# A change to a kernel

A Trainium2 kernel in raw Bass. Each change is traced through the code before it is run; then its result is given, and at the end why.

## The inputs

From the reference program:

~~~python
kernel_name = 'mk_cond_seq_d4_seqx_r8_4514a8'
~~~

The reference program's inputs, by name, type and shape:

~~~text
x: float32 [32, 128, 144]
cond_1152: float32 [32, 144]
L0_cond_w_mod: float32 [144, 864]
L0_cond_b_mod: float32 [864]
L0_cond_w_qkv: float32 [144, 432]
L0_cond_b_qkv: float32 [432]
L0_cond_g_q: float32 [9]
L0_cond_g_k: float32 [9]
L0_cond_w_proj: float32 [144, 144]
L0_cond_b_proj: float32 [144]
L0_cond_w1: float32 [144, 576]
L0_cond_b1: float32 [576]
L0_cond_w2: float32 [576, 144]
L0_cond_b2: float32 [144]
L1_cond_P: float32 [144, 64]
L1_cond_W: float32 [2016, 144]
L1_cond_b: float32 [2016]
L2_cond_W_qkv: float32 [144, 432]
L2_cond_b_qkv: float32 [432]
L2_cond_W_proj: float32 [144, 144]
L2_cond_b_proj: float32 [144]
L2_cond_W_fc1: float32 [144, 576]
L2_cond_b_fc1: float32 [576]
L2_cond_W_fc2: float32 [576, 144]
L2_cond_b_fc2: float32 [144]
L2_cond_W_ada: float32 [144, 864]
L2_cond_b_ada: float32 [864]
L3_cond_w_adaln: float32 [144, 864]
L3_cond_b_adaln: float32 [864]
L3_cond_w_qkv: float32 [144, 432]
L3_cond_b_qkv: float32 [432]
L3_cond_w_proj: float32 [144, 144]
L3_cond_b_proj: float32 [144]
L3_cond_w_gate: float32 [144, 4]
L3_cond_w1: float32 [4, 144, 576]
L3_cond_b1: float32 [4, 576]
L3_cond_w2: float32 [4, 576, 144]
L3_cond_b2: float32 [4, 144]
~~~

## The kernel

This version passes the check below. Parts that the changes do not touch are left out, as marked.

~~~python
from collections import deque
from contextlib import ExitStack
import numpy as np
import concourse.bass as bass
from concourse import mybir
F32 = mybir.dt.float32
F32R = mybir.dt.float32r
BF = mybir.dt.bfloat16
ALU = mybir.AluOpType
ACT = mybir.ActivationFunctionType
AX = mybir.AxisListType
B, T, C, NH, HD, FF, D = 32, 128, 144, 16, 9, 576, 64
G = 4
NG = B // G
# ... lines 15 to 18 left out
SGC = 144
LAY = (0, 2, 3)
NE = {0: 1, 2: 1, 3: 4}
# ... lines 22 to 24 left out
ROTS = {6: (0, 1), 7: (2, 3, 4, 5, 6, 7)}
X_PART = (0, 1, 2, 2, 3, 3, 3, 3)
PC = C + 4
SH_A, SC_A, G_A, SH_M, SC_M, G_M = range(6)
NQK, NVA, NT = 3, 4, 3
NGA = 3
KAT = 548
PIECES = []
for l_, part_, width_ in ((0, "q", 432), (0, "f", FCOLS[0]), (2, "q", 432), (2, "f", FCOLS[2]), (3, "q", 432),
                          (3, "f", FCOLS[3])):
    PIECES += [(l_, part_, c, min(SGC, width_ - c)) for c in range(0, width_, SGC)]
def last_piece(l, part):
    return max(j for j, p in enumerate(PIECES) if p[0] == l and p[1] == part)
def experts():
# ... lines 39 to 61 stand in the diff
def cols(x):
    return int(np.prod(x.shape[1:]))
class Probe:
    def __init__(self, name, steps):
        self.name, self.steps, self.step, self.pending, self.parts = name, steps, None, [], {}
    def walk(self):
        for self.step in self.steps:
            yield self.step
    def wait_ge(self, sem, value):
        self.pending.append((id(sem), value))
    def part(self, ns, table=None):
        if self.name == "pe" and self.step not in self.parts:
            ns += TURN
        p = Part(self.pending, ns, table)
        self.pending = []
        self.parts.setdefault(self.step, []).append(p)
        return p
# ... lines 79 to 81 left out
    def matmul(self, o, x, y, start, stop):
        n = cols(y)
        if y.dtype != F32:
            return self.part(15 + 0.43 * n if x.shape[0] > 32 else 36)
        if n <= 16:
            return self.part(300)
        return self.part(65 if cols(x) == 32 and x.shape[0] == 128 and n == 128 else 150 if x.shape[0] == 64 and n <= 128 else 8 + 1.67 * n)
    def transpose(self, o, x, y):
        return self.part(115)
# ... lines 91 to 93 left out
    def copy(self, o, x):
        return self.lane(cols(o))
# ... lines 96 to 101 left out
    def tensor_tensor(self, o, x, y, op):
        return self.part(400 + 157 * cols(o)) if op == ALU.pow else self.lane(cols(o))
    def tensor_scalar(self, o, x, s1, s2, op0, op1=None):
        if self.name == "pool":
            return self.part(460 + 1.55 * cols(o))
        return self.lane(cols(o), 0 if isinstance(s1, float) or cols(o) < 32 else 80)
# ... lines 108 to 111 left out
    def tensor_reduce(self, o, x, axis, op, negate=False):
        return self.lane(cols(x))
    def reciprocal(self, o, x):
        return self.part(60 + 6.4 * cols(o))
    def bn_stats(self, o, x):
        return self.lane(cols(x))
# ... lines 118 to 127 stand in the diff
    engines = list(probes)
    made, maker, total, parts = set(), {}, {}, {}
    for e in engines:
        parts[e] = {s: p for s, p in probes[e].parts.items() if s is not None}
        for s, ps in parts[e].items():
            for p in ps:
                for sem, by in p.signals:
# ... lines 135 to 156 left out
                todo.setdefault(s, set()).add(e)
    idle = {kind: deque(numbers) for kind, numbers in BANKS.items()}
    held, bank, before, last = {}, {}, {}, {}
    doing, running, loaded = {e: None for e in engines}, {e: False for e in engines}, "exp"
# ... lines 161 to 167 stand in the diff
        c = freed_by(*s)
        own = {sem for e in engines for x in (s, c) for p in parts[e].get(x, ()) for sem, _ in p.signals}
        return all(met([x for x in p.waits if x[0] not in own]) for e in ("act", "dve") for p in parts[e].get(c, ()))
    def could(e, s):
        if s[0] in MIXED and mixed[e][0] != s or not met(parts[e][s][0].waits):
# ... lines 173 to 179 stand in the diff
        return all(place[q[0]] - place[s] > START["lend"] for q in (heads["pe"]["s1"], heads["pe"]["s2"]) if q)
    def begin(e):
        ready = [q[0] for q in heads[e].values() if q and could(e, q[0])]
        if not ready:
            return False
        late = lambda s: START["switch"] if parts[e][s][0].table not in (None, "dma", loaded) else 0.0
        s = min(ready, key=lambda s: place[s] + late(s))
        heads[e][s[0]].popleft()
        if s[0] in MIXED:
            mixed[e].popleft()
# ... lines 190 to 204 stand in the diff
        if running[e]:
            return
        if doing[e] is None and not begin(e):
            if e == "pe" and gap is None and (idle["S"] or idle["B"]):
                gap = now, (idle["S"] or idle["B"])[-1]
            return
        if e == "pe":
            if gap is not None and doing[e][1] == 0:
                hums = int((now - gap[0] - HUM[1]) / HUM[0] / slow)
                work.append((gap[0], gap[0] + hums * HUM[0] * slow))
                for _ in range(hums):
                    use = "hum", (len(lists[e]),)
                    lists[e].insert(-1, use)
                    bank[use], before[use] = (gap[1],), {last[gap[1]]} if gap[1] in last else set()
            gap = None
# ... lines 220 to 223 left out
        ns = p.ns
        if p.table in ("exp", "gelu") and p.table != loaded:
            ns, loaded = ns + LOAD, p.table
# ... lines 227 to 246 left out
    while events:
        first = min(events)
        events.remove(first)
        now, _, e, signal = first
        if signal:
# ... lines 252 to 259 stand in the diff
                doing[e] = None
                if s in todo:
                    todo[s].discard(e)
                    if not todo[s]:
                        for use in held.pop(s, ()):
                            for b in bank[use]:
                                idle["S" if b in BANKS["S"] else "B"].append(b)
                                last[b] = use
        if not events or min(events)[0] > now:
            for e in engines:
# ... lines 270 to 309 stand in the diff
            put(p + PAIR[stage][l], stage, u)
        for stage in ("xt", "xe"):
            for k in range(2):
# ... lines 313 to 320 left out
    for m in range(NM):
# ... lines 322 to 324 left out
        for stage in ("mln", "mxh", "mxs") + (("rt",) if l == 2 else ()):
# ... lines 326 to 329 left out
        ne = NE[LAY[l]]
# ... lines 331 to 342 left out
        if m in ROTS:
            for k, r in enumerate(ROTS[m]):
# ... lines 345 to 350 left out
                put(s + 0.52, "rr", r)
                put(s + 0.58, "rw", r)
                for t in range(2):
# ... lines 354 to 363 stand in the diff
        put(s + 0.06, "qc", k)
        put(s + START["q1"], "q1", k)
        put(s + START["q2"], "q2", k)
    s = START["qr"] + START["qr step"] * D
    for k, stage in enumerate(("qm", "qv", "qg")):
# ... lines 369 to 386 left out
class Waits:
    def __init__(self, engine):
        self.engine, self.met = engine, {}
    def wait_ge(self, sem, value):
        if value > self.met.get(sem, 0) or isinstance(self.engine, Probe):
# ... lines 392 to 398 stand in the diff
    return name, PER.get(name, 1) * i + k + 1
def program(nc, a, out):
    SEM.clear()
    st = ExitStack()
    with st:
        def sb(name, shape, dt=F32):
            return st.enter_context(nc.sbuf_tensor("s_" + name, shape, dt))
        def pst(name, shape, dt=F32):
            return st.enter_context(nc.psum_tensor("p_" + name, shape, dt))
        X = sb("X", [128, B, C])
        eye = sb("eye", [128, 128])
        ltm = sb("ltm", [128, 64])
        half = sb("half", [128, 32])
        halfp = sb("halfp", [128, 1])
        WQ, WF, wp, packC, packP, w2, b1 = {}, {}, {}, {}, {}, {}, {}
# ... lines 414 to 425 left out
        with ExitStack() as early:
            def eb(name, shape):
                return early.enter_context(nc.sbuf_tensor("s_" + name, shape, F32))
            SC = eb("SC", [128, NPAIR, 2, D])
# ... lines 430 to 432 left out
            HS = eb("HS", [128, NPAIR, D])
            CS2 = eb("CS2", [128, 32, HD])
            MRS = [eb(f"MRS{i}", [32, 4, 80]) for i in range(2)]
            condT1, condT2 = eb("cT1", [128, B]), eb("cT2", [17, B])
            ex1, ex2 = eb("ex1", [128, B]), eb("ex2", [16, B])
            sT1, sT2 = eb("sT1", [128, B]), eb("sT2", [17, B])
            eye2, gqk = eb("eye2", [128, 64]), eb("gqk", [128, 32, HD])
            U1, U2, UT = eb("U1", [128, 128]), eb("U2", [16, 128]), eb("UT", [128, C])
            T1, SH, TAU, WY = eb("T1", [64, C]), eb("SH", [64, D]), eb("TAU", [64, D]), eb("WY", [64, 8, D])
            VS, sc, JK, JS, JW = eb("VS", [64, C]), eb("scq", [64, 16]), eb("JK", [64, C]), eb("JS", [64, C]), eb("JW", [128, 16])
            V1, V2, YB = eb("V1", [128, D]), eb("V2", [16, D]), eb("YB", [64, 2, D])
            WE = eb("WM1", [128, 864]), eb("WM2", [17, 864])
            ZT, WZ = RW1
# ... lines 446 to 448 left out
        packC[3] = sb("pC3", [128, 4 * 725])
# ... lines 450 to 454 left out
        SG, SGS = sb("SG", [128, 2, SGC]), sb("SGS", [80, 2, SGC])
# ... lines 456 to 458 left out
        VA = [sb(f"VA{i}", [128, NH, 32]) for i in range(NVA)]
        KT = [sb(f"KT{i}", [128, 4, 128], F32R) for i in range(NT)]
        QT = [sb(f"QT{i}", [128, 4, 128], F32R) for i in range(NT)]
# ... lines 462 to 467 left out
        OT = [sb(f"OT{i}", [128, 512]) for i in range(2)]
# ... lines 469 to 476 left out
        FM = (sb("FM1", [128, 512]), sb("FM2", [80, 512]))
# ... lines 478 to 481 left out
        H = [sb(f"H{i}", [128, 5, 512]) for i in range(2)]
        MA = [CQ[i][:].rearrange("p a b -> p (a b)").rearrange("p (n c) -> p n c", n=2) for i in range(2)]
        rt, rw, rt3 = sb("rt", [128, 8, 16]), sb("rw", [128, 2, 16]), sb("rt3", [128, 2, 64])
        WM = [(Pm[0][:, 0:1024], Pm[0][0:17, 1024:2048]), (WE[0][:, :], WE[1][:, :])]
        MR = [H[0][0:32, 2 * i:2 * i + 2, :].rearrange("p a b -> p (a b)") for i in range(2)]
        MODS = {0: (WM[0], MR[0], MRS[0]), 2: (WM[1], MR[1], MRS[1]), 3: (WM[1], MR[1], MRS[1])}
        SB = [pst("S0", [128, 2048])]
        BK = [pst(f"B{i}", [128, 512]) for i in range(4)]
        vsc = nc.dram_tensor("vscratch", (B, 4096), F32, kind="Internal").ap()
        gsc = {l: nc.dram_tensor(f"gates{l}", (B, 2, C), F32, kind="Internal").ap() for l in LAY}
# ... lines 492 to 499 left out
        place = order()
        early_end = at("re", NG - 1, 1)
        def over(stage, i):
# ... lines 503 to 547 left out
            if stage == "e6":
                return [at("e6v", i[0])]
            if stage == "e7":
# ... lines 551 to 566 stand in the diff
        def both(n, stride, first):
            v = QK[n % NQK][:, 0:2 * stride].rearrange("p (w x) -> p w x", w=2)[:, :, first:first + 512]
            return v.rearrange("p w (h s) -> p w h s", s=32)
# ... lines 570 to 581 left out
        def sync_program(e):
# ... lines 583 to 585 left out
            e.dma_start(eye[:], a["eye"]).then_inc(SEM["d_first"], 16)
            for l in (0,):
                e.dma_start(MODS[l][0][0][:, 0:864], a[f"mod{l}"][0:128]).then_inc(SEM[f"d_mod{l}"], 16)
                e.dma_start(MODS[l][0][1][:, 0:864], a[f"mod{l}"][128:145]).then_inc(SEM[f"d_mod{l}"], 16)
            xr = a["x"].rearrange("b t c -> t b c")
            e.dma_start(X[:, 0:G, :], xr[:, 0:G, :]).then_inc(SEM["d_x0"], 16)
            e.dma_start(half[:], a["half"]).then_inc(SEM["d_small"], 16)
# ... lines 593 to 636 stand in the diff
                    w.wait_ge(f"d_gs{l}", 16)
                    if n >= NGA:
                        w.wait_ge(*at("xa", n - NGA))
                    e.dma_start(GA[n % NGA][:], gsc[l][n % B:n % B + 1, 0, :].to_broadcast([128, C])).then_inc(SEM[f"d_ga{n % NGA}"], 16)
                elif stage == "md":
                    n = i[0]
                    w.wait_ge(*at("me", n))
# ... lines 644 to 646 left out
                elif stage == "gm":
                    m, hf = i
# ... lines 649 to 676 left out
        def gpsimd_program(e):
# ... lines 678 to 696 left out
            for stage, i in steps["pool"]:
# ... lines 698 to 726 left out
                    e.tensor_tensor(VEM[:, 1, :], VEM[:, 0, :], half[:, 0:G], ALU.pow).then_inc(SEM["mlp"], 1)
                elif stage == "de":
                    m, x, hf = i
# ... lines 730 to 741 left out
        def scalar_program(e):
# ... lines 743 to 746 left out
            def modulate(l, f, b, dst1, dst2, bk, s1, v1, s2, v2):
                w.wait_ge(*at("mod_ok", LAY.index(l)))
                if l == 0:
                    e.activation(dst1, bk[:, 0:128], ACT.Identity, bias=MT1[l][:, f, b:b + 1],
                                 scale=MT1[l][:, f + 1, b:b + 1]).then_inc(SEM[s1], 1)
                else:
                    w.wait_ge(s1, v1)
# ... lines 754 to 769 stand in the diff
                    k, r = j % 2, slice(c0, c0 + c)
                    W_ = (WQ if part == "q" else WF)[l]
                    w.wait_ge(f"d_sg{k}", 32 * (j // 2 + 1))
                    if l == 0 and part == "q" and c0 < 2 * C:
# ... lines 774 to 779 stand in the diff
                    n = i[0]
                    u, k, l, b = n // 2, n % 2, LAY[n // B], n % B
                    w.wait_ge(*at("xt", n))
# ... lines 783 to 835 left out
                elif stage == "me":
# ... lines 837 to 840 left out
                    e.copy(MS[n % 2][:, :], bank["mt", i][0:2 * NH, 0:128]).then_inc(SEM["me"], 1)
                elif stage == "ex":
                    n = i[0]
                    w.wait_ge(*at("s2", n))
# ... lines 845 to 851 stand in the diff
                    w.wait_ge(*at("pv", n))
                    if n >= 2:
                        w.wait_ge(*at("ot", n - 2))
                    e.copy(OT[n % 2][:], bank["pv", i][:, :]).then_inc(SEM["oe"], 1)
# ... lines 856 to 883 left out
                elif stage == "rt":
# ... lines 885 to 887 left out
                    e.activation(rt[:, 3, :], rt[:, 2, :], ACT.Exp).then_inc(SEM["rta"], 1)
                elif stage == "ue":
                    m, x, c = i
                    l, k = LAY[m // NG], HIDX[m, x]
                    n = 128 if c < 4 else 64
                    w.wait_ge(*at("up", k, c))
# ... lines 894 to 899 stand in the diff
                    w.wait_ge(f"d_pc{l}", 16)
                    e.activation(H[k % 2][0:n, c, :], bank["up", i][0:n, :], ACT.Gelu_apprx_tanh,
                                 bias=b1[l][0:n, 5 * x + c:5 * x + c + 1]).then_inc(SEM["ge"], 1)
# ... lines 903 to 915 left out
                elif stage == "rw":
# ... lines 917 to 920 left out
                    for t in range(2):
                        half_of = lambda x: x[64 * t:64 * t + 64, :].rearrange("p (a b) -> p a b", a=4)[:, t:4:2, :]
                        ins = e.copy(half_of(WZ), half_of(bank["rr", i]))
# ... lines 924 to 957 left out
                elif stage == "sq":
                    k, n = i
                    w.wait_ge(*at("sq", k, n))
                    bv = bank["sq", i][:, :].rearrange("p (a b) -> p a b", a=4)
                    e.mul(SC[:, 4 * n:4 * n + 4, 1, :], bv[:, :, 0:64], -2.0).then_inc(SEM["sqc"], 1)
        def vector_program(e):
            w = Waits(e)
            chain = [0]
            def link(ins):
                chain[0] += 1
                ins.then_inc(SEM["dseq"], 1)
            def after():
                w.wait_ge("dseq", chain[0])
# ... lines 971 to 985 left out
                e.tensor_tensor(sT[0:n, :], ex[0:n, :], cT[0:n, :], ALU.mult).then_inc(SEM["sil"], 1)
            def stats(bs, ST, MV, VE, done):
# ... lines 988 to 993 left out
                e.tensor_scalar(VE[:, 0, :], MV[:, :, 1], EPS, None, ALU.add).then_inc(SEM[done], 1)
            def normal(bs, MV, VE, XH, done):
                for k, b in enumerate(bs):
# ... lines 997 to 1009 stand in the diff
                        if q == 3:
# ... lines 1011 to 1044 stand in the diff
                        SEM["wl"], 1)
                elif stage == "ln":
                    u = i[0]
                    l, b = LAY[2 * u // B], 2 * u % B
# ... lines 1049 to 1067 left out
                    e.tensor_scalar(FA[0][:, 128 * k:128 * k + 128], bank["xt", i][:, 0:128], MT1[l][:, 1, b:b + 1],
                                    MT1[l][:, 0, b:b + 1], ALU.mult, ALU.add).then_inc(SEM["xe1v"], 1)
# ... lines 1070 to 1087 left out
                    e.tensor_scalar(s[:, 2, :], s[:, 0, :], 1.0 / HD, EPS, ALU.mult, ALU.add).then_inc(SEM["n1"], 1)
# ... lines 1089 to 1097 left out
                    e.tensor_tensor(CQ[n % 2][:, 0:NH, :], CQ[n % 2][:, 0:NH, :], gqk[:, 0:NH, :], ALU.mult).then_inc(SEM["n2"], 1)
# ... lines 1099 to 1106 left out
                    e.tensor_tensor(low_parts(n), src, high_parts(n).bitcast(F32), ALU.subtract).then_inc(SEM["r1"], 1)
# ... lines 1108 to 1112 left out
                    e.tensor_copy(QT[n % NT][:], bank["qt", i][:, :].rearrange("p (j t) -> p j t", j=4)).then_inc(
                        SEM["qev"], 1)
# ... lines 1115 to 1119 left out
                    e.tensor_reduce(MX[n % 2][:, :], bank["s1", i][:, :].rearrange("p (h k) -> p h k", h=NH), AX.X, ALU.max,
                                    negate=True).then_inc(SEM["mx"], 1)
# ... lines 1122 to 1129 left out
                    e.tensor_tensor(q[:, NH:2 * NH], f[:, :], q[:, 0:NH].bitcast(F32), ALU.subtract).then_inc(SEM["mq"], 1)
# ... lines 1131 to 1144 left out
                    e.tensor_tensor(GA[n % NGA][:], bank["pj", i][:, 0:C], GA[n % NGA][:], ALU.mult).then_inc(SEM["py"], 1)
# ... lines 1146 to 1172 left out
                    e.tensor_scalar(FM[0][:, 128 * k:128 * k + 128], bank["mxt", i][:, 0:128], MT1[l][:, 3, b:b + 1],
                                    MT1[l][:, 2, b:b + 1], ALU.mult, ALU.add).then_inc(SEM["mxe1v"], 1)
# ... lines 1175 to 1189 left out
                    e.tensor_copy(R(0), bank["rt", i][:, 0:16]).then_inc(SEM["rtv"], 1)
# ... lines 1191 to 1217 left out
                    e.tensor_tensor(W2, R2(5), rt[:, 7, 0:4].unsqueeze(2).to_broadcast([128, 4, 4]), ALU.mult).then_inc(SEM["rtv"], 1)
# ... lines 1219 to 1225 left out
                        e.tensor_tensor(GM[hf][:], yv, GM[hf][:], ALU.mult).then_inc(SEM["de"], 1)
# ... lines 1227 to 1242 left out
                            e.tensor_tensor(GM[hf][:], MA[hf], GM[hf][:], ALU.mult).then_inc(SEM["de"], 1)
# ... lines 1244 to 1266 left out
                    e.tensor_scalar(sc[:, 2:3], VS[:, 0:1], 0.0, 2.0, ALU.is_ge, ALU.mult).then_inc(SEM["q1"], 1)
# ... lines 1268 to 1295 left out
                    e.tensor_tensor(GO[:, :, :], bank["qg", i][0:64, 0:64].unsqueeze(1).to_broadcast([64, 6, D]), WY[:, 0:6, :],
                                    ALU.mult).then_inc(SEM["wyd"], 1)
                elif stage == "qz":
                    w.wait_ge(*at("wyt", 3 + 2 * i[0]))
                    e.tensor_tensor(TB[:, :, :], TB[:, :, :], bank["qz", i][0:64, 0:128].rearrange("p (a b) -> p a b", a=2),
                                    ALU.add).then_inc(SEM["wyd"], 1)
# ... lines 1302 to 1312 left out
                    e.tensor_tensor(HS[:, r, :], HS[:, r, :], bank["e3", i][:, 0:256].rearrange("p (a b) -> p a b", a=4),
                                    ALU.subtract).then_inc(SEM["e3v"], 1)
# ... lines 1315 to 1338 left out
                    e.tensor_tensor(HS[:, r, :], SC[:, r, 0, :], bank["e7", i][:, 0:256].rearrange("p (a b) -> p a b", a=4),
                                    ALU.subtract).then_inc(SEM["e7v"], 1)
                    w.wait_ge(*at("e7v", n))
                    e.tensor_copy(SC[:, r, 0, :], HS[:, r, :]).then_inc(SEM["sqb"], 1)
                elif stage == "sq":
# ... lines 1344 to 1346 left out
                    bv = bank["sq", i][:, :].rearrange("p (a b) -> p a b", a=4)
# ... lines 1348 to 1354 left out
        def tensor_program(e):
            w = Waits(e)
            w.wait_ge("d_first", 48)
            def take(stage, i):
                for f in bank_free[stage, i]:
                    w.wait_ge(*f)
                return bank[stage, i]
# ... lines 1362 to 1366 left out
            def turn(n, part, bk):
                for j in range(4):
                    c = KAT * part + 128 * j
                    r = e.transpose(bk[:, 128 * j:128 * j + 128], QK[n % NQK][:, c:c + 128].bitcast(F32), eye[:, :])
                return r
            for stage, i in steps["pe"]:
# ... lines 1373 to 1396 stand in the diff
                    bk = take(stage, i)
                    w.wait_ge(*at("xh", u, k))
                    w.wait_ge(*at("xhp", u, k))
                    e.transpose(bk[:, 0:128], XHA[:, k, 0:128], eye[:, :])
                    e.transpose(bk[0:80, 128:256], XHA[:, k, 128:208], eye[:, :]).then_inc(SEM["xt"], 1)
# ... lines 1402 to 1418 left out
                elif stage == "s1":
# ... lines 1420 to 1423 left out
                    for h in range(NH):
                        j, r = divmod(h, 4)
                        c, q = 512 * r + 128 * j, slice(32 * r, 32 * r + 27)
                        ins = e.matmul(bk[:, c:c + 128], QT[n % NT][q, j, :], KT[n % NT][q, j, :], start=True, stop=True)
# ... lines 1428 to 1433 left out
                elif stage == "s2":
# ... lines 1435 to 1437 left out
                    for h in range(NH):
                        j, r = divmod(h, 4)
                        c, q = 512 * r + 128 * j, slice(32 * r, 32 * r + 29)
                        ins = e.matmul(bk[:, c:c + 128], KT[n % NT][q, j, :], QT[n % NT][q, j, :], start=True, stop=True)
# ... lines 1442 to 1632 left out
        programs = {"sp": sync_program, "pool": gpsimd_program, "act": scalar_program, "dve": vector_program, "pe": tensor_program}
# ... lines 1634 to 1637 left out
        steps, banks, before = plan(probes, place, [id(SEM["dseq"])])
        for use, k in banks.items():
# ... lines 1640 to 1658 left out
        wm, bm, wq, bq, wp, bp, w1, b1, w2, b2 = (g[pre + n] for n in ns)
# ... lines 1660 to 1666 left out
        ms = np.zeros((80, m.shape[1]), f)
# ... lines 1668 to 1671 left out
        proj = np.zeros((201, C + 4), f)
# ... lines 1673 to 1718 left out
~~~

## The check

Each version is built for the chip and then run in the instruction-level simulator with its race detector on. The run must end, and the outputs must be finite and agree with the reference within bounds. A version can fail by a data race, a semaphore race, a deadlock, NaN or inf, wrong values, a read of memory that it has not written, or a refusal by the build. The simulator fills memory that was never written with NaN and refuses most reads of bytes that still belong to an earlier tile.

## Change 1, to the kernel above

~~~diff
--- before.py
+++ after.py
@@ -39,23 +39,21 @@
     return [(m, x) for m in range(NM) for x in range(NE[LAY[m // NG]])]
 EXPERTS = experts()
 HIDX = {mx: k for k, mx in enumerate(EXPERTS)}
-FREED = {"xt": "xe", "qt": "qe", "kt": "ke", "mt": "me", "pv": "oe", "ot": "on", "nt": "ne", "pj": "py", "mxt": "mxe",
+FREED = {"ma": "mc", "mo": "mv", "xt": "xe", "qt": "qe", "kt": "ke", "mt": "me", "pv": "oe", "ot": "on", "nt": "ne", "pj": "py", "mxt": "mxe",
          "up": "ue", "dn": "de", "rxt": "rxe", "ru": "rz", "rr": "rw", "rv": "re", "qb": "qc", "s1": "mx", "s2": "ex"}
-IN_PLACE = ("mod", "rt", "qv", "qg", "qx", "qz", "qw", "qu", "e1", "e3", "e5", "e6", "e7", "sq")
+IN_PLACE = ("rt", "qv", "qg", "qx", "qz", "qw", "qu", "e1", "e3", "e5", "e6", "e7", "sq")
 BANKS = {"S": range(0, 4), "B": range(4, 8)}
 def freed_by(stage, i):
     if stage == "qkv":
         return "v" if i[0] < B else "r1", i
     return FREED[stage], i
-def uses(step):
-    return 2 if step[0] == "mod" else 1
 def bank_kind(stage):
     if stage in ("s1", "s2"):
         return "S"
     return "B" if stage in FREED or stage == "qkv" or stage in IN_PLACE else None
 class Part:
     def __init__(self, waits, ns, table):
-        self.waits, self.ns, self.table, self.signals = waits, ns, table, []
+        self.waits, self.ns, self.table, self.signals, self.size = waits, ns, table, [], 0
     def then_inc(self, sem, by):
         self.signals.append((id(sem), by))
         return self
@@ -118,10 +116,13 @@
     def bn_aggr(self, o, x):
         return self.lane(cols(o))
     def dma_start(self, o, x):
-        return self.part(600, "dma")
-MIXED = ("mod", "wt", "rt")
+        p = self.part(550, "dma")
+        p.size = 4 * int(np.prod(o.shape))
+        return p
+MIXED = ("rt",)
 HOP = {"pe": 240, "act": 145, "dve": 130, "pool": 100, "sp": 60}
-LAND, LOAD, TURN = 2200, 1300, 60
+LAND, LOAD, TURN = 2000, 1300, 60
+RATE = 170
 WINDOW, SLOW_BELOW, FAST_ABOVE = 3413, 0.6, 0.95
 HUM = 220, 250
 def plan(probes, place, ignored):
@@ -161,7 +162,7 @@
     lists = {e: [] for e in engines}
     events, count, now = [], 0, 0.0
     work, slow, window = deque(), 2, WINDOW
-    gap = None
+    gap, queue = None, 0.0
     def met(waits):
         return all(value.get(sem, 0) >= v for sem, v in waits)
     def reader_ready(s):
@@ -173,7 +174,7 @@
             return False
         kind = bank_kind(s[0]) if e == "pe" else None
         if kind:
-            enough = len(idle["B"]) >= uses(s) or uses(s) == 1 and idle["S"] and lendable(s) if kind == "B" else len(idle["S"]) == 4
+            enough = idle["B"] or idle["S"] and lendable(s) if kind == "B" else len(idle["S"]) == 4
             return enough and (s[0] in IN_PLACE or s[0] == "qkv" or reader_ready(s))
         return True
     def lendable(s):
@@ -190,15 +191,14 @@
         lists[e].append(s)
         doing[e] = s, 0
         kind = bank_kind(s[0]) if e == "pe" else None
-        for k in range(uses(s) if kind else 0):
-            use = (s[0], s[1] + (k,)) if s[0] == "mod" else s
+        if kind:
             if kind == "S":
-                bank[use] = tuple(idle["S"])
+                bank[s] = tuple(idle["S"])
                 idle["S"].clear()
             else:
-                bank[use] = (idle["B"] or idle["S"]).popleft(),
-            before[use] = {last[b] for b in bank[use] if b in last}
-            held.setdefault(s if s[0] in IN_PLACE else freed_by(*s), []).append(use)
+                bank[s] = (idle["B"] or idle["S"]).popleft(),
+            before[s] = {last[b] for b in bank[s] if b in last}
+            held.setdefault(s if s[0] in IN_PLACE else freed_by(*s), []).append(s)
         return True
     def advance(e):
         nonlocal count, loaded, gap
@@ -252,8 +252,10 @@
             value[signal[0]] = value.get(signal[0], 0) + signal[1]
         else:
             s, k = doing[e]
+            if e == "sp":
+                queue = max(queue, now) + parts[e][s][k].size / RATE
             for x in parts[e][s][k].signals:
-                events.append((now + (LAND if parts[e][s][k].table == "dma" else HOP[e]), count, e, x))
+                events.append(((queue + LAND if e == "sp" else now + HOP[e]), count, e, x))
                 count += 1
             running[e], doing[e] = False, (s, k + 1)
             if k + 1 == len(parts[e][s]):
@@ -270,40 +272,54 @@
                 advance(e)
     assert not any(q for e in engines for q in heads[e].values()), [(e, doing[e]) for e in engines]
     return lists, bank, before
-PAIR = {"ln": (1.014, -3.858, -0.236), "xh": (-2.659, -2.746, -0.062), "xt0": (-2.083, -2.124, -1.416),
-        "xe0": (-2.918, -0.992, 0.702), "xt1": (-1.801, -1.377, -0.008), "xe1": (-2.522, -0.864, 1.614),
-        "xs": (-1.335, 2.902, 0.958)}
-TILE = {"qkv": (-0.92, -1.078, -0.617), "v": (-1.27, 0.267, -1.49), "n1": (-0.619, 3.926, 3.577), "n2": (-0.11, -0.652, 0.734),
-        "h1": (-1.068, -1.883, -3.041), "r1": (0.16, -0.461, -0.383), "qt": (0.3, 0.272, 0.045), "qe": (-0.001, 0.197, 1.774),
-        "kt": (0.605, 0.528, 0.464), "ke": (0.935, 0.922, -0.755), "mq": (1.138, 0.31, -0.039), "mt": (1.014, 0.835, -0.489),
-        "me": (1.254, -0.639, -1.337), "pv": (1.631, 1.455, -0.268), "oe": (2.313, 0.357, 0.037), "ga": (-2.151, -4.374, 3.241),
-        "ot": (2.003, -1.227, 1.978), "on": (2.191, -2.17, -1.643), "nt": (2.168, 1.628, 0.934), "ne": (2.096, -0.056, -1.281),
-        "pj": (2.962, 0.267, -1.273), "py": (2.988, 2.056, 3.446), "s1": (0.372, -0.251, 1.365), "mx": (0.402, -0.747, 2.097),
-        "s2": (1.131, 0.47, 2.057), "ex": (-1.592, 6.762, 11.356), "md": (1.18, 5.952, 7.434)}
-GROUP = {"mln": (-0.067, -0.658, 0.637), "mxh": (-1.126, 0.008, 0.204), "mxt": (1.041, 0.145, 0.708),
-         "mxe": (1.517, -0.86, -3.394), "mxs": (-1.492, -7.438, -11.689), "rt": (-10.765, -5.108, -22.617)}
-EXPERT = {"up": (1.671, -3.152, 1.262), "ue": (7.714, 1.255, 3.871), "gm": (-0.409, 5.259, 0.683), "dn": (2.438, 3.817, 3.089),
-          "de": (2.828, 3.639, 3.124)}
-STEP = {"mxt": (0.602, 0.809, 0.08), "up": (0.046, 0.699, 0.057), "dn": (0.52, 0.583, 0.716), "expert": (0.789, 0.445, 0.845)}
-START = {"layer 2": 4.649, "layer 3": 5.44, "mlp": (2.593, 2.669, 3.215), "mlp last": (2.674, 2.455, 2.102),
-         "mlp step": (4.102, 2.369, 3.882), "rot": 3.568, "rot step": 0.682, "qr": 0.055, "qr step": 0.484, "e1": -5.965,
-         "e1 step": 0.627, "e2": -0.287, "e3": -1.749, "e5": 2.713, "e6": 2.951, "sq": 6.444, "sq step": 1.461, "q1": 0.631,
-         "q2": -3.187, "switch": 3.613, "lend": 0.485}
+PAIR = {"ln": (-2.659, -2.832, -2.422), "xh": (-1.946, -2.233, -1.716), "xt0": (-1.721, -2.071, -1.418),
+        "xe0": (-1.703, -2.011, -1.346), "xt1": (-1.616, -2.071, -1.34), "xe1": (-1.478, -1.971, -1.178),
+        "xs": (-1.396, -1.873, -1.149)}
+TILE = {"qkv": (-0.95, -0.837, -0.363), "v": (-0.812, -0.715, -0.741), "n1": (-0.8, 0.113, 0.087), "n2": (-0.05, 0.113, 0.087),
+        "h1": (-0.138, -0.888, -0.914), "r1": (0.12, -0.63, -0.656), "qt": (0.36, 0.36, 0.334), "qe": (0.42, 0.42, 0.394),
+        "kt": (0.44, 0.44, 0.437), "ke": (0.5, 0.52, 0.497), "mq": (0.95, 0.92, 0.924), "mt": (1.08, 1.05, 1.069),
+        "me": (1.15, 1.151, 1.139), "pv": (1.755, 1.616, 1.534), "oe": (1.956, 1.716, 1.634), "ga": (0.5, 0.626, 0.5),
+        "ot": (2.096, 2.016, 1.748), "on": (2.197, 1.976, 1.834), "nt": (2.297, 2.055, 1.986), "ne": (2.357, 2.115, 2.046),
+        "pj": (2.436, 2.235, 2.336), "py": (2.516, 1.657, 1.758), "s1": (0.62, 0.64, 0.617), "mx": (0.68, 0.7, 0.677),
+        "s2": (1.249, 1.25, 1.239), "ex": (1.309, 1.31, 1.284), "md": (1.18, 1.181, 1.169)}
+GROUP = {"mln": (0, 0, 0), "mxh": (0.218, 0.218, 0.061), "mxt": (0.4, 0.4, 0.4), "mxe": (0.385, 0.48, 0.48),
+         "mxs": (0.967, -0.09, 0.138), "rt": (1.179, 1.384, 1.564)}
+EXPERT = {"up": (1.2, 1.202, 1.2), "ue": (1.288, 1.3, 1.253), "gm": (0.485, 0.819, 0.453), "dn": (2.467, 2.493, 2.635),
+          "de": (2.493, 2.566, 2.664)}
+STEP = {"mxt": (0.12, 0.209, 0.205), "up": (0.18, 0.18, 0.201), "dn": (0.45, 0.346, 0.541), "expert": (1, 0.829, 1)}
+START = {"layer 2": 4.5, "layer 3": 4.519, "mlp": (2.6, 2.6, 2.6), "mlp last": (2.6, 2.6, 2.6), "mlp step": (3, 3, 4), "rot": 3.4,
+         "rot step": 0.7, "qr": 0.1, "qr step": 0.48, "e1": -7, "e1 step": 0.373, "e2": -2.5, "e3": 1, "e5": 2, "e6": 3, "sq": 7,
+         "sq step": 1.435, "q1": 0.456, "q2": 0.26, "switch": 0.3, "lend": 0.3, "mod 0": -9, "mod 2": 2, "mod 3": 3, "gates": 0.2,
+         "piece": 0.4, "wq 0": -8.5, "wf 0": 0.5, "wf step": 0.3, "wq 2": 6, "wf 2": 2.4, "wq 3": 1.5, "x": -8.5, "x step": 0.4}
 def order():
     at = []
     def put(pos, stage, *i):
         at.append((pos, len(at), stage, i))
     def n_pos(n):
         return n + (0.0, START["layer 2"], START["layer 3"])[n // B]
-    put(-9.0, "mod", 0)
-    for j in range(last_piece(0, "q") + 1):
-        put(-8.5 + 0.1 * j, "wt", j)
-    for j in range(last_piece(0, "q") + 1, last_piece(0, "f") + 1):
-        put(0.5 + 0.3 * (j - 3), "wt", j)
-    put(2.0, "mod", 2)
-    put(3.0, "mod", 3)
-    for j in range(last_piece(0, "f") + 1, last_piece(2, "q") + 1):
-        put(6.0 + 0.3 * (j - 8), "wt", j)
+    for l in LAY:
+        s = START[f"mod {l}"]
+        put(s - 1.5, "mw", l)
+        for hf in range(2):
+            put(s + 0.1 * hf, "ma", l, hf)
+            put(s + 0.1 * hf + 0.05, "mc", l, hf)
+        for k, stage in enumerate(("ms", "mo", "mv")):
+            put(s + 0.2 + 0.05 * k, stage, l)
+        put(s + START["gates"], "mg", l)
+    def pieces(l, part, s, step):
+        first = min(j for j, p in enumerate(PIECES) if p[0] == l and p[1] == part)
+        put(s - 0.3, "pk", l, part)
+        for j in range(first, last_piece(l, part) + 1):
+            put(s + step * (j - first) - START["piece"], "wd", j)
+            for k, stage in enumerate(("wc", "wt", "wl")):
+                if stage != "wc" or j < 2:
+                    put(s + step * (j - first) + 0.05 * k, stage, j)
+    pieces(0, "q", START["wq 0"], 0.1)
+    pieces(0, "f", START["wf 0"], START["wf step"])
+    pieces(2, "q", START["wq 2"], 0.3)
+    for k in range(1, 4):
+        put(START["x"] + START["x step"] * k, "xl", k)
+    put(START["x"] + 2 * START["x step"], "el")
     for u in range(NA // 2):
         p, l = n_pos(2 * u), 2 * u // B
         for stage in ("ln", "xh", "xs"):
@@ -354,10 +370,9 @@
                     put(s + 0.68 + 0.05 * t, "rv", r, t)
                     put(s + 0.74 + 0.05 * t, "re", r, t)
             if m == NG - 1:
-                for j in range(last_piece(2, "q") + 1, last_piece(2, "f") + 1):
-                    put(p + 2.4 + 0.2 * (j - 11), "wt", j)
-                for j in range(last_piece(2, "f") + 1, len(PIECES)):
-                    put(s + 1.5 + 0.3 * (j - 16), "wt", j)
+                pieces(2, "f", p + START["wf 2"], 0.2)
+                pieces(3, "q", s + START["wq 3"], 0.3)
+                pieces(3, "f", s + START["wq 3"] + 0.9, 0.3)
     for k in range(D):
         s = START["qr"] + START["qr step"] * k
         put(s, "qb", k)
@@ -392,7 +407,7 @@
             self.met[sem] = value
             self.engine.wait_ge(SEM[sem], value)
 SEM = {}
-PER = {"rtv": 2, "cc": 2, "qc": 2, "xsh": 2, "mxsh": 2, "xh": 2, "xhp": 2, "mxhp": G, "mxh": G, "mxt": G, "mxe": 2 * G, "up": 5, "ge": 5,
+PER = {"mod_mm": 2, "mod_cp": 2, "rtv": 2, "cc": 2, "qc": 2, "xsh": 2, "mxsh": 2, "xh": 2, "xhp": 2, "mxhp": G, "mxh": G, "mxt": G, "mxe": 2 * G, "up": 5, "ge": 5,
        "dn": 2, "de": 2, "madd": 2, "rxt": G, "rxe_v": G, "rxe_a": G, "rv": 2, "re": 2, "sq": 4, "sqc": 4,
        "sqo": 4, "sqs": 4, "dm0": 32}
 def at(name, i=0, k=0):
@@ -551,16 +566,16 @@
                 return [at("e7v", i[0])]
             if stage == "sq":
                 return [at("sqo", i[0], i[1]), at("sqc", i[0], i[1])]
-            if stage == "mod":
-                k = LAY.index(i[0])
-                return [("mod_cp", 2 * k + 2)] if i[1] else [at("mod_tv", k)]
+            if stage == "ma":
+                return [at("mod_cp", LAY.index(i[0]), i[1])]
+            if stage == "mo":
+                return [at("mod_tv", LAY.index(i[0]))]
             if stage == "s1":
                 return [at("mx", i[0])]
             if stage == "s2":
                 return [at("ex", i[0])]
             raise ValueError(stage)
-        bank = {u: SB[0] if bank_kind(s) == "S" else BK[0] for s, i in place if bank_kind(s)
-                for u in ([(s, i + (0,)), (s, i + (1,))] if s == "mod" else [(s, i)])}
+        bank = {(s, i): SB[0] if bank_kind(s) == "S" else BK[0] for s, i in place if bank_kind(s)}
         bank_free = {u: [] for u in bank}
         def stack(n, part):
             return QK[n % NQK][:, KAT * part:KAT * part + 512].rearrange("p (h s) -> p h s", s=32)
@@ -593,44 +608,44 @@
             e.dma_start(gqk[:], a["gqk"].rearrange("a (h d) -> a h d", d=HD).to_broadcast([128, 32, HD])).then_inc(SEM["d_small"], 16)
             e.dma_start(T1[:], a["qr"]).then_inc(SEM["d_qr"], 16)
             e.dma_start(WY[:], a["wy"].rearrange("p (a b) -> p a b", a=8)).then_inc(SEM["d_qr"], 16)
-            first = True
             for stage, i in steps["sp"]:
-                if stage == "wt":
+                if stage == "mw" and i[0]:
+                    l = i[0]
+                    if l == 3:
+                        w.wait_ge(*at("mod_mm", 1, 1))
+                    e.dma_start(WM[1][0][:, 0:864], a[f"mod{l}"][0:128]).then_inc(SEM[f"d_mod{l}"], 16)
+                    e.dma_start(WM[1][1][:, 0:864], a[f"mod{l}"][128:145]).then_inc(SEM[f"d_mod{l}"], 16)
+                elif stage == "mg":
+                    l, k = i[0], LAY.index(i[0])
+                    w.wait_ge(*at("mod_cp", k, 1))
+                    e.dma_start(gsc[l], MODS[l][1][:, 0:864].rearrange("p (k c) -> p k c", c=C)[:, G_A:G_M + 1:G_M - G_A, :]).then_inc(
+                        SEM[f"d_gs{l}"], 16)
+                elif stage == "xl":
+                    r = slice(G * X_PART.index(i[0]), G * (NG - X_PART[::-1].index(i[0])))
+                    e.dma_start(X[:, r, :], xr[:, r, :]).then_inc(SEM[f"d_x{i[0]}"], 16)
+                elif stage == "el":
+                    e.dma_start(eye2[:], a["eye2"]).then_inc(SEM["d_late"], 16)
+                    e.dma_start(ltm[:], a["ltm"]).then_inc(SEM["d_late"], 16)
+                elif stage == "pk":
+                    l, part = i
+                    if l == 3:
+                        w.wait_ge(*early_end)
+                    if part == "q":
+                        e.dma_start(packP[l][0][:], a[f"proj{l}"][0:128]).then_inc(SEM[f"d_pp{l}"], 16)
+                        e.dma_start(packP[l][1][:], a[f"proj{l}"][128:201]).then_inc(SEM[f"d_pp{l}"], 16)
+                    else:
+                        if l == 2:
+                            w.wait_ge(*at("dn", HIDX[NG - 1, 0], 1))
+                        e.dma_start(packC[l][:], a[f"pack{l}"]).then_inc(SEM[f"d_pc{l}"], 16)
+                elif stage == "wd":
                     j = i[0]
                     l, part, c0, c = PIECES[j]
                     k = j % 2
                     if j >= 2:
                         w.wait_ge(*at("wl", j - 2))
-                    if l == 3:
-                        w.wait_ge(*early_end)
-                    if part == "q" and c0 == 0:
-                        e.dma_start(packP[l][0][:], a[f"proj{l}"][0:128]).then_inc(SEM[f"d_pp{l}"], 16)
-                        e.dma_start(packP[l][1][:], a[f"proj{l}"][128:201]).then_inc(SEM[f"d_pp{l}"], 16)
-                    if part == "f" and c0 == 0:
-                        if l == 2:
-                            w.wait_ge(*at("dn", HIDX[NG - 1, 0], 1))
-                        e.dma_start(packC[l][:], a[f"pack{l}"]).then_inc(SEM[f"d_pc{l}"], 16)
                     lo = c0 + (432 if part == "f" else 0)
                     e.dma_start(SG[:, k, 0:c], a[f"main{l}"][0:128, lo:lo + c]).then_inc(SEM[f"d_sg{k}"], 16)
                     e.dma_start(SGS[:, k, 0:c], a[f"mains{l}"][:, lo:lo + c]).then_inc(SEM[f"d_sg{k}"], 16)
-                    if first and j == last_piece(0, "q"):
-                        first = False
-                        e.dma_start(WM[1][0][:, 0:864], a["mod2"][0:128]).then_inc(SEM["d_mod2"], 16)
-                        e.dma_start(WM[1][1][:, 0:864], a["mod2"][128:145]).then_inc(SEM["d_mod2"], 16)
-                        for k in range(1, 4):
-                            r = slice(G * X_PART.index(k), G * (NG - X_PART[::-1].index(k)))
-                            e.dma_start(X[:, r, :], xr[:, r, :]).then_inc(SEM[f"d_x{k}"], 16)
-                        e.dma_start(eye2[:], a["eye2"]).then_inc(SEM["d_late"], 16)
-                        e.dma_start(ltm[:], a["ltm"]).then_inc(SEM["d_late"], 16)
-                elif stage == "mod":
-                    l, k = i[0], LAY.index(i[0])
-                    if l == 3:
-                        w.wait_ge("mod_cp", 4)
-                        e.dma_start(WM[1][0][:, 0:864], a["mod3"][0:128]).then_inc(SEM["d_mod3"], 16)
-                        e.dma_start(WM[1][1][:, 0:864], a["mod3"][128:145]).then_inc(SEM["d_mod3"], 16)
-                    w.wait_ge("mod_cp", 2 * k + 2)
-                    e.dma_start(gsc[l], MODS[l][1][:, 0:864].rearrange("p (k c) -> p k c", c=C)[:, G_A:G_M + 1:G_M - G_A, :]).then_inc(
-                        SEM[f"d_gs{l}"], 16)
                 elif stage == "ga":
                     n = i[0]
                     l = LAY[n // B]
@@ -754,16 +769,15 @@
                 e.activation(dst2, bk[0:80, 128:256], ACT.Identity, bias=MT2[l][:, f, b:b + 1],
                              scale=MT2[l][:, f + 1, b:b + 1]).then_inc(SEM[s2], 1)
             for stage, i in steps["act"]:
-                if stage == "mod":
-                    l = i[0]
+                if stage == "mc":
+                    l, hf = i
                     k = LAY.index(l)
+                    w.wait_ge(*at("mod_mm", k, hf))
                     if l == 3:
                         w.wait_ge("d_gs2", 16)
                         w.wait_ge(*at("mod_t", 1))
                         w.wait_ge(*at("mod_rs", 1))
-                    for hf in range(2):
-                        w.wait_ge("mod_mm", 2 * k + hf + 1)
-                        e.copy(MODS[l][1][:, 432 * hf:432 * hf + 432], bank["mod", (l, hf)][0:32, 0:432]).then_inc(SEM["mod_cp"], 1)
+                    e.copy(MODS[l][1][:, 432 * hf:432 * hf + 432], bank["ma", i][0:32, 0:432]).then_inc(SEM["mod_cp"], 1)
                 elif stage == "wt":
                     j = i[0]
                     l, part, c0, c = PIECES[j]
@@ -774,6 +788,8 @@
                         w.wait_ge("wc", c0 // C + 1)
                     if l == 2 and part == "f":
                         w.wait_ge(*at("up", HIDX[NG - 1, 0], 4))
+                    if l == 3:
+                        w.wait_ge(*early_end)
                     e.copy(W_[0][:, r], SG[:, k, 0:c]).then_inc(SEM["wh"], 1)
                     e.copy(W_[2][:, r], SGS[:, k, 0:c]).then_inc(SEM["wh"], 1)
                 elif stage == "xe":
@@ -845,7 +861,7 @@
                     if n >= 2:
                         w.wait_ge(*at("pv", n - 2))
                     elif n == 0:
-                        w.wait_ge("mod_cp", 2)
+                        w.wait_ge(*at("mod_mm", 0, 1))
                     e.activation(Pm[n % 2][:, :], bank["s2", i][:, :], ACT.Exp, scale=SCALE).then_inc(SEM["ex"], 1)
                 elif stage == "oe":
                     n = i[0]
@@ -894,6 +910,7 @@
                     if k >= 2:
                         w.wait_ge(*at("dn", k - 2, 1))
                     else:
+                        w.wait_ge("d_gs0", 16)
                         w.wait_ge("d_gs3", 16)
                         w.wait_ge(*at("mod_t", 2))
                         w.wait_ge(*at("mod_rs", 2))
@@ -997,13 +1014,14 @@
                     m_, r_ = MV[:, k, 0:1], VE[:, 1, k:k + 1]
                     e.tensor_scalar(XH[:, k, 0:128], X[:, b, 0:128], m_, r_, ALU.subtract, ALU.mult).then_inc(SEM[done], 1)
             for stage, i in steps["dve"]:
-                if stage == "mod":
+                if stage == "ms":
                     l = i[0]
                     k = LAY.index(l)
                     mr, mrs = MODS[l][1:]
-                    w.wait_ge("mod_cp", 2 * k + 2)
+                    w.wait_ge(*at("mod_cp", k, 1))
                     if l == 3:
                         w.wait_ge(*at("mod_t", 1))
+                    after()
                     for q, kind in enumerate((SH_A, SC_A, SH_M, SC_M)):
                         ins = e.tensor_copy(mrs[:, q, :].rearrange("p (a c) -> p a c", c=16)[:, 0:5:2, :],
                                             mr[:, C * kind + 128:C * kind + 144].unsqueeze(1).to_broadcast([32, 3, 16]))
@@ -1011,34 +1029,41 @@
                             ins.then_inc(SEM["mod_rs"], 1)
                         else:
                             link(ins)
+                elif stage == "mv":
+                    l = i[0]
+                    k = LAY.index(l)
                     w.wait_ge(*at("mod_t", k))
-                    bv = bank["mod", (l, 0)][:, 0:256].rearrange("p (k c) -> p k c", k=4)
+                    bv = bank["mo", i][:, 0:256].rearrange("p (k c) -> p k c", k=4)
                     link(e.tensor_copy(MT1[l][:, :, :], bv[:, :, 0:32]))
                     e.tensor_copy(MT2[l][:, :, :], bv[0:80, :, 32:64]).then_inc(SEM["mod_tv"], 1)
                     after()
                     link(e.tensor_scalar(MT1[l][:, 1:4:2, :], MT1[l][:, 1:4:2, :], 1.0, None, ALU.add))
                     w.wait_ge(*at("mod_tv", k))
                     e.tensor_scalar(MT2[l][:, 1:4:2, :], MT2[l][:, 1:4:2, :], 1.0, None, ALU.add).then_inc(SEM["mod_ok"], 1)
-                elif stage == "wt":
+                elif stage == "wc":
+                    j = i[0]
+                    k = j % 2
+                    w.wait_ge(f"d_sg{k}", 32 * (j // 2 + 1))
+                    if j:
+                        w.wait_ge(*at("wc", j - 1))
+                    for n, d in ((128, SG), (80, SGS)):
+                        v = d[:, k, :].rearrange("p (h d) -> p h d", d=HD)
+                        s = JW[0:n, :]
+                        after()
+                        link(e.tensor_reduce(s, v, AX.X, ALU.add))
+                        after()
+                        link(e.tensor_scalar(s, s, 1.0 / HD, None, ALU.mult))
+                        after()
+                        ins = e.tensor_tensor(v, v, s.unsqueeze(2).to_broadcast([n, NH, HD]), ALU.subtract)
+                        if n == 80:
+                            ins.then_inc(SEM["wc"], 1)
+                        else:
+                            link(ins)
+                elif stage == "wl":
                     j = i[0]
                     l, part, c0, c = PIECES[j]
                     k, r = j % 2, slice(c0, c0 + c)
                     W_ = (WQ if part == "q" else WF)[l]
-                    if l == 0 and part == "q" and c0 < 2 * C:
-                        w.wait_ge(f"d_sg{k}", 32 * (j // 2 + 1))
-                        for n, d in ((128, SG), (80, SGS)):
-                            v = d[:, k, :].rearrange("p (h d) -> p h d", d=HD)
-                            t = JW[0:n, :]
-                            after()
-                            link(e.tensor_reduce(t, v, AX.X, ALU.add))
-                            after()
-                            link(e.tensor_scalar(t, t, 1.0 / HD, None, ALU.mult))
-                            after()
-                            ins = e.tensor_tensor(v, v, t.unsqueeze(2).to_broadcast([n, NH, HD]), ALU.subtract)
-                            if n == 80:
-                                ins.then_inc(SEM["wc"], 1)
-                            else:
-                                link(ins)
                     w.wait_ge("wh", 2 * j + 2)
                     link(e.tensor_tensor(W_[1][:, r], SG[:, k, 0:c], W_[0][:, r].bitcast(F32), ALU.subtract))
                     e.tensor_tensor(W_[2][32:49, r], SGS[32:49, k, 0:c], W_[2][32:49, r].bitcast(F32), ALU.subtract).then_inc(
@@ -1373,24 +1398,26 @@
                 if stage == "hum":
                     bk = take(stage, i)
                     e.matmul(bk[:, 0:128], eye[:, :], eye[:, :], start=True, stop=True)
-                elif stage == "mod":
+                elif stage == "ma":
+                    l, hf = i
+                    wm = MODS[l][0]
+                    w.wait_ge("sil", 2)
+                    w.wait_ge(f"d_mod{l}", 32)
+                    bk = take(stage, i)
+                    c = slice(432 * hf, 432 * hf + 432)
+                    e.matmul(bk[0:32, 0:432], sT1[:, :], wm[0][:, c], start=True, stop=False)
+                    e.matmul(bk[0:32, 0:432], sT2[:, :], wm[1][:, c], start=False, stop=True).then_inc(SEM["mod_mm"], 1)
+                elif stage == "mo":
                     l = i[0]
                     k = LAY.index(l)
-                    wm, mr, mrs = MODS[l]
-                    w.wait_ge("sil", 2)
-                    w.wait_ge(f"d_mod{l}", 32)
-                    for hf in range(2):
-                        bk = take("mod", (l, hf))
-                        c = slice(432 * hf, 432 * hf + 432)
-                        e.matmul(bk[0:32, 0:432], sT1[:, :], wm[0][:, c], start=True, stop=False)
-                        e.matmul(bk[0:32, 0:432], sT2[:, :], wm[1][:, c], start=False, stop=True).then_inc(SEM["mod_mm"], 1)
-                    bk = take("mod", (l, 0))
-                    w.wait_ge("mod_cp", 2 * k + 2)
+                    mr, mrs = MODS[l][1:]
+                    bk = take(stage, i)
+                    w.wait_ge(*at("mod_cp", k, 1))
                     w.wait_ge(*at("mod_rs", k))
                     for q, kind in enumerate((SH_A, SC_A, SH_M, SC_M)):
                         e.transpose(bk[:, 64 * q:64 * q + 32], mr[:, C * kind:C * kind + 128], eye[0:32, 0:32])
-                        t = e.transpose(bk[0:80, 64 * q + 32:64 * q + 64], mrs[:, q, :], eye[0:32, 0:32])
-                    t.then_inc(SEM["mod_t"], 1)
+                        ins = e.transpose(bk[0:80, 64 * q + 32:64 * q + 64], mrs[:, q, :], eye[0:32, 0:32])
+                    ins.then_inc(SEM["mod_t"], 1)
                 elif stage == "xt":
                     n = i[0]
                     u, k = n // 2, n % 2
~~~

### Trace

1. Hunks in order.
- `FREED`, `IN_PLACE`: stage `mod` becomes `ma`→`mc` and `mo`→`mv`, and `uses` goes.
- `Part.size`, `RATE`, `LAND`, `queue`: planner timing only.
- `MIXED` shrinks to `("rt",)`.
- `begin`: one use per step.
- Position tables and `order()`: new stages `mw ma mc ms mo mv mg pk wd wc wl xl el`.
- `PER`: `mod_mm` and `mod_cp` get 2.
- `over` and `bank`: keyed by `ma`, `mo`.
- Sync: the `wt` and `mod` branches split into `mw mg xl el pk wd`.
- ACT: `mc`; `wt` gains `early_end`; `ex` 0 waits `mod_mm`; `ue` gains `d_gs0`.
- DVE: `ms`, `mv`, `wc`, `wl`. PE: `ma`, `mo`.

2. Counters. `at(name, i, k)` gives `PER*i + k + 1`. `at("mod_mm", 0, 1)` is 2, `("mod_mm", 1, 1)` is 4, and `("mod_cp", 2, 1)` is 6. PE increments `mod_mm` once per `ma`, in the order (0,0), (0,1), (2,0), (2,1), (3,0), (3,1), since positions are -9, 2, 3 with 0.1 per half and `heads[e]` holds one queue per stage. The six `mc` steps increment `mod_cp` in the same order. Values 1 to 6 match.

3. PSUM. `ma (l,hf)` is held until `("mc", (l,hf))`, and the next user waits `at("mod_cp", LAY.index(l), hf)`, which the reading copy increments. `mo (l,)` is held until `mv (l,)`, and the next user waits `mod_tv`, incremented by the second DVE copy out of the bank. Could the first copy still be reading? VectorE's queue is strict FIFO, and the Trainium skill ("VectorE: DVE Perf Modes") states that the next op does not start until the pipe empties; that covers a read that was issued first. One `mo` takes its own bank where the old code reused that of (l,0), and `mv` reads `bank["mo", i]`. Names agree.

4. Planner readiness. `reader_ready` for `mo` drops waits on the semaphores of `mo` and `mv`: `mod_t` and `mod_tv` are both its own. For `ma (3,0)` the reader also needs `d_gs2`, `mod_t`≥2 and `mod_rs`≥2. These come from `mg 2`, `mo 2` and `ms 2`, none of which needs `ma 3`. Chain for l=2: `mw`→`ma`→`mc`→`ms`→`mo`→`mv`, with `mg` after `mc`. For l=3, `mw` needs `mod_mm`≥4. No cycle. The assert would stop a plan that stuck; each emitted order is one in which the waits were met.

5. Mod buffers. `WM[1]` is loaded for l=2 with no earlier user among the printed lines, then for l=3 after `w.wait_ge(*at("mod_mm", 1, 1))`, so both l=2 matmul pairs are done. `WM[0]` lies in `Pm[0]`. Does `ex` 0 overwrite it too early, now that `mod_cp` 2 is not waited? The new wait `mod_mm`≥2 covers both `ma 0` reads, which are the readers of those bytes.

6. `MR[1]` for l=3: `mc` waits `d_gs2` 16 (the gates DMA has read), `mod_t`≥2 (transposes) and `mod_rs`≥2 (DVE copies). `MRS[1]`: `ms` 3 waits `mod_t`≥2. `mo` waits `mod_cp` 2k+2 and `mod_rs` k+1. The `mod_rs` increment rides on the fourth copy, and the first three precede it on the same FIFO engine.

7. `MR[0]` and `MR[1]` sit in `H[0]`. The first `ue` (k=0) waits `d_gs0`, `d_gs3`, `mod_t`≥3 and `mod_rs`≥3. ACT already waited `d_gs2` at `mc` 3. The added `d_gs0` line covers gates 0. `mod_t`≥3 means `mo` 0, 2 and 3 are done, the stage queue keeping their order.

8. `mv`: two copies out of PSUM, `after()` before changing `MT1`, and `mod_tv` k+1 before changing `MT2`. The MT1 add is issued ahead of the add that increments `mod_ok`. This is the earlier sequence with `ms` split off; the extra `after()` in `ms` waits only on already emitted `dseq` increments.

9. Pieces. j=0: `wd` loads SG[:,0] and SGS[:,0], `d_sg0`=32; `wc` waits 32, centres in place, `wc`=1; `wt` waits `d_sg0` 32 and `wc` 1, giving `wh`=2; `wl` waits 2, giving `wl`=1. j=1 uses slot 1, `wc`=2. `order()` omits `wc` unless j<2, which is exactly c0 0 and 144 of l=0 "q". j=2 waits `wl`≥1 before refilling slot 0; `d_sg0` reaches 64 and `wt` waits 32*(1+1). A middle piece j=9 waits `wl`≥8 and slot 1 goes to 160 = 32*5. The last piece follows the same formula. JW reuse by `wc` 1 is ordered by `at("wc", 0)` and by `after()` between ops.

10. Removed wait: sync no longer waits `early_end` before the l=3 SG loads. SG is filled from the first layer while the early buffers are live, so it cannot share their bytes. The l=3 destinations in the space of the early buffers do need it: `packC[3]` is loaded by `pk` after `w.wait_ge(*early_end)`, ACT writes `W_` after its own `early_end`, and DVE `wl` waits `wh` from ACT. All three writers are covered. Allocation lines of `WQ[3]` and `packP[3]` are left out.

11. Does `early_end` cover PE reads of `WE`, `sT1` and `MRS[1]` by `ma 3` and `mo 3`? It is `re` of the last rotation, which depends on PE `rv` issued long after position 3. Matmuls complete in program order, so the reads are done.

12. Layer 2 "f": the sync stream used to wait `dn(HIDX[NG-1,0],1)` ahead of SG too. Now `pk (2,"f")` holds that wait before `packC[2]`. ACT `wt` still waits `up(...,4)` before overwriting `WF`. `pk (3,"q")` stays behind `pk (2,"f")` in one stage queue, so it inherits the `dn` wait. `pk (2,"q")` loses only `wl` of an early piece, which could not have ordered any `pj` read of layer 0.

13. Is the stage order monotone? `pk`: -8.8, 0.2, 5.7, p+2.1, s+1.2, s+2.1. `wd`: l=2 "f" starts at p+2.0 in steps of 0.2, and l=3 "q" starts at s+1.1. The line setting s for this group is left out; with "rot" 3.4 above p it stays later. Pieces keep index order.

14. Sync leftovers. `mw` with l=0 takes no branch, its loads being in the preamble. `xl` 1, 2, 3 load samples 4:8, 8:16 and 16:32, as before. `el` gives two increments of `d_late`, as before. `xr` is defined above the loop. No new semaphore name appears, and `size` needs only `o.shape`.

15. `queue` is assigned in the plan body's `while`, not in a nested function, so no `nonlocal` is missing. The new times affect the chosen order, and every order still carries its waits. Dropping `mod` and `wt` from `MIXED` frees them from each other and from `rt`; steps 5 to 9 found a semaphore for each shared buffer visible.

16. Weighing: no fault appears in the printed lines. The riskiest new access is the l=3 weight write by ACT into space of the early buffers, now that the SG loads run ahead; `if l == 3: w.wait_ge(*early_end)` in `wt` closes it. The gates in `H[0]` come next, closed by `d_gs0`. What remains is a hidden dependence on issue order in omitted lines. The forecast is that the version passes.

Verdict before the run: it passes the check (chance of passing: 81 in 100).

### Result

The version passed the check.

## Why change 1 passed

A near version failed with a data race:

~~~text
RaceCondition: Single-core race (core 0)
WRITE(s_WFh3) without proper synchronization with prior op WRITE(s_RW11) which is Activation instruction #833, but this WRITE is only synchronized with Activation instructions through #831.
Prior Instruction I-3623 : ACT TensorCopy wait:S[m_rv]>=6 out=[dt.float32@s_RW11_set:[[512, 64], [256, 2], [1, 128]]] in=[dt.float32@p_B0_set:[[512, 64], [256, 2], [1, 128]]] 
Current Instruction I-3632 : ACT TensorCopy wait:S[m_d_sg1]>=320 out=[dt.float32r@s_WFh3_set:[[2368, 128], [1, 144]]] in=[dt.float32@s_SG_set+144:[[288, 128], [1, 144]]]  update:S[m_wh]++1
~~~

From that version to this one:

~~~diff
--- before.py
+++ after.py
@@ -789,4 +789,6 @@
                     if l == 2 and part == "f":
                         w.wait_ge(*at("up", HIDX[NG - 1, 0], 4))
+                    if l == 3:
+                        w.wait_ge(*early_end)
                     e.copy(W_[0][:, r], SG[:, k, 0:c]).then_inc(SEM["wh"], 1)
                     e.copy(W_[2][:, r], SGS[:, k, 0:c]).then_inc(SEM["wh"], 1)
~~~

The likeliest break was the layer-3 weights entering space that the early buffers still use. Before the change, the sync engine ran `w.wait_ge(*early_end)` ahead of every layer-3 SG load, so ACT's wait on `d_sg` carried it. The change moves that wait to `pk`, and `wd` now loads SG without it. ACT's `wt` therefore needs its own `if l == 3: w.wait_ge(*early_end)`, and DVE's `wl` inherits it through `wh`.

The near version differs only by lacking those two lines. Its message names a write of `s_WFh3` that is not synchronized with an earlier write of `s_RW11`, both on ACT. The current copy waits `m_d_sg1>=320`, which is 32*(19//2+1), so j=19. The prior copy waits `m_rv>=6`, which is `at("rv", 2, 1)`. Its half-tile pattern is that of the `rw` copies into `WZ`, so it most likely belongs to rotation 3; its wait line is left out. `early_end` is `at("re", NG - 1, 1)`, value 16, so the weight copy was most likely emitted with rotation 3 under way and rotations 4 to 7 still to come. Its DMA wait did not order it with the earlier write, and nothing in it waits for the later rotations.

The overlap of the two names is shown by the message; the allocation lines are left out. The deciding rule, a wait before bytes are reused, comes from the code and the message. Damage on a chip is likely but not run.

The trace in hindsight. The forecast was right. Step 10 decided it: it found the removed sync wait and named all three kinds of writer; step 16 ranked that access first, and the near run confirms it.

Step 3 is false where it says "the next op does not start until the pipe empties": the same page adds that a next op that is not held starts earlier, and calls the gap no data-visibility fence. The simulator accepts the `mod_tv` release; the chip was not run. Step 6 leans on the same FIFO argument for the first three `ms` copies.

Step 11 rests on a guess, "issued long after position 3": `begin` picks among ready steps, so position alone proves no order. The pass settles this for the emitted order only. Steps 10 and 13 name left-out lines; step 12's claim about `packP[2]` also rests on unseen allocation.

To carry over. When a wait is taken off a staging DMA that used to gate the copies behind it, list every later writer into the reused space and check that each now holds the wait itself or inherits it through a semaphore.
